# A change to a kernel

A Trainium2 kernel in raw Bass for eight cores. Each change is traced through the code before it is run; then its result is given, and at the end why.

## The inputs

From the reference program:

~~~python
kernel_name = 'mk_seq_preln_d1_jaxref_1024_4bc8af'
~~~

The reference program's inputs, by name, type and shape, before any split over the cores:

~~~text
L0_attn_x: float32 [4, 4096, 1024]
L0_attn_Wq: float32 [1024, 1024]
L0_attn_bq: float32 [1024]
L0_attn_Wk: float32 [1024, 1024]
L0_attn_bk: float32 [1024]
L0_attn_Wv: float32 [1024, 1024]
L0_attn_bv: float32 [1024]
L0_attn_Wo: float32 [1024, 1024]
L0_attn_bo: float32 [1024]
L0_ffn_wqkv: float32 [2, 1024, 1536]
L0_ffn_q_scale: float32 [2, 64]
L0_ffn_k_scale: float32 [2, 64]
L0_ffn_wo: float32 [2, 512, 1024]
L0_ffn_ln_g: float32 [2, 1024]
L0_ffn_ln_b: float32 [2, 1024]
L0_ffn_w1: float32 [2, 1024, 5460]
L0_ffn_b1: float32 [2, 5460]
L0_ffn_w2: float32 [2, 2730, 1024]
L0_ffn_b2: float32 [2, 1024]
~~~

## The kernel

This version passes the check below. Parts that the changes do not touch are left out, as marked.

~~~python
import numpy as np
import ml_dtypes
import contextlib
import dataclasses
import concourse.bass as bass
import concourse.mybir as mybir
from concourse.bass_utils import run_bass_kernel_spmd
from concourse.alu_op_type import AluOpType as OP
F32 = mybir.dt.float32
BF16 = mybir.dt.bfloat16
AF = mybir.ActivationFunctionType
AX = mybir.AxisListType.X
bfloat16 = ml_dtypes.bfloat16
B, T, DIM = 4, 4096, 1024
HEADS, HD = 8, 64
HID = 2730
NJ = 22
NEG = -30000.0
TINY = 1e-24
EPS = 1e-5
WIN = 2816
U0 = 508
NOWN = WIN - U0
HALF0 = 2308
NWT = WIN // 128
NXT = 32
GW = 384
NG = 6
RING = 1152
RW1 = 5
OTW = 392
T0 = (-508, 1280)
def kcol(u):
    return (u - 128) % RING
def vslot(u):
    return ((u - 128) % RING) // 128
@dataclasses.dataclass
class Step:
# ... lines 39 to 47 left out
    b0: int = 0
    b1: int = 0
    j0: int = 0
    j1: int = 0
@dataclasses.dataclass
class KvGroup:
# ... lines 54 to 56 left out
    qn: int
    qc: int
@dataclasses.dataclass
class AttTile:
# ... lines 61 to 65 left out
    nk: int
    qc: int
    mask: int
    mc: int
KVG = [KvGroup(0, 0, 128, 0, 0), KvGroup(0, 128, 384, 4, 0)]
# ... lines 71 to 74 left out
TILES = []
# ... lines 76 to 82 left out
NT = len(TILES)
GT = [[k for k in range(NT) if TILES[k].l == f // NG and TILES[k].g == f % NG] for f in range(2 * NG)]
GN = [sum(TILES[k].m for k in ks) for ks in GT]
def kv_jobs(kg):
    G = KVG[kg]
    return [(1, p) for p in range(4)] + ([(0, p) for p in range(4)] if G.qn else [])
# ... lines 89 to 97 left out
class Order:
    def __init__(self):
        self.steps, self.by, self.turn, self.count = [], {}, dict(a=0, t=0, v=0, b0=0, b1=0), {}
    def put(self, kind, **at):
        s = Step(kind, **at)
        s.n = self.count.get(kind, 0)
        self.count[kind] = s.n + 1
        holds = {"x": ("t" if s.i % 2 == 0 else "v",) if s.i < NWT else (), "f_tr": ("t",), "f_k": ("a",),
                 "f_v": ("a",), "f_r": ("a",), "f_a": ("a",), "f_b": ("a",), "os": ("a",), "ot": ("t",),
                 "ox2": ("b0", "b1"), "oy": ("v",), "kq": ("a",), "kr": ("t", "v"), "vp": ("a",), "S": ("a",),
                 "T": ("t",), "A": ("v",) if s.h == 0 else (), "wo": ("a",), "l2": ("a",), "w1": ("b0", "b1"),
                 "w2": ("b0",) if s.h == 0 else ("b1",), "xt": ("a",), "wx": ("a",)}.get(kind, ())
        if kind == "A" and s.h > 0:
            s.v = self.turn["v"] - 1
        for b in holds:
# ... lines 113 to 120 left out
            else:
                s.b1 = self.turn[b]
            self.turn[b] += 1
        self.steps.append(s)
# ... lines 125 to 171 left out
def kv_groups_of(f):
    return [0, 1, 2] if f == 0 else [8, 9] if f == 6 else [f + 2] if f < 6 else [f + 3]
# ... lines 174 to 190 left out
def a_part(f, left):
    out = []
    if f < 2 * NG:
        tail = []
        if f >= 0:
            at = GT[f][-1]
            tail = {0: [("wm", dict(i=at))], 2: [("l1", dict(i=at))], 4: [("ln", dict(i=at))],
                    5: [("l2", dict(i=at, g=f))]}
            if at + 1 < NT:
                tail[1] = [("xl", dict(i=at + 1))]
# ... lines 201 to 213 left out
    if f == NG:
        out += [("w2ld", dict(l=1)), ("b2ld", dict(l=1))]
    for j in range(NJ):
        n = NJ * f + j
        out.append(("w1", dict(l=f // NG, g=f, i=j)))
        if n + RW1 < 2 * NG * NJ:
            out.append(("w1l", dict(l=(n + RW1) // NJ // NG, i=n + RW1)))
    return out
def b_part(f):
# ... lines 223 to 225 left out
    slots = len(units) + 3 if units else 2 * (hi - lo)
    parts = [(n, j) for n in range(lo, hi) for j in range(NJ)]
    out, later, at_part, started = [], {}, 0, []
    if 0 <= nxt + 1 < 2 * NG:
# ... lines 230 to 234 left out
    def ffn(upto):
        nonlocal at_part
        while at_part < upto:
            n, j0 = parts[at_part]
            j1 = min(NJ, j0 + upto - at_part)
            if j0 == 0:
                if n + 2 < hi and not (n + 2 == hi - 1 and units):
# ... lines 242 to 247 left out
            else:
                out.append(("wp", dict(l=l, i=n, h=W2N[n][2], j0=j0, j1=j1)))
            if j1 == NJ:
                out.append(("we", dict(l=l, i=n)))
                out.append(("st", dict(l=l, i=n)))
# ... lines 253 to 255 left out
    def cast(n):
        return [("xc", dict(i=n)), ("xt", dict(i=n))]
    if nxt == 0:
        out.append(("xl", dict(i=0)))
    for k in range(slots):
# ... lines 261 to 278 left out
        if 0 <= k - 3 < len(units):
            at, h = units[k - 3]
            if h == HEADS - 1:
                out.append(("wo", dict(i=at)))
                if at != GT[nxt][-1]:
# ... lines 284 to 287 left out
                    later.setdefault(k + 2, []).append(("ln", dict(i=at)))
                    later.setdefault(k + 3, []).append(("l2", dict(i=at, g=nxt)))
                    if f >= 0 and at == GT[nxt][0]:
                        later.setdefault(k + 1, []).append(("rl", dict(i=hi - 1)))
# ... lines 292 to 297 left out
        for kind, at in piece:
# ... lines 299 to 304 left out
    for kind, at in part:
        o.put(kind, **at)
    for f in range(2 * NG):
        for kind, at in a_part(f, left):
            o.put(kind, **at)
        part, left = b_part(f)
        for kind, at in part:
# ... lines 312 to 314 left out
ORDER = whole_order()
STEPS, BY = ORDER.steps, ORDER.by
def key_pieces(tile):
    out, p, n = [], 0, 128 * tile.nk
    while p < n:
        w = min(n - p, RING - kcol(tile.k0 + p), 512 - p if p < 512 else n - p)
        out.append((p, kcol(tile.k0 + p), w))
        p += w
    return out
def mask_pieces(tile):
    if tile.mask == 4:
        return [(0, 128), (512, 128)]
    n = 128 * tile.nk
    return [(p, min(512, n - p)) for p in range(0, n, 512)]
def x2_no(i):
    return 16 * len([k for k in range(3, i + 1) if k % 8 == i % 8])
def xf_no(i):
    return 16 * len([k for k in range(3, i + 1) if k % 3 == i % 3])
def xin_no(i):
    return 16 * sum(3 if TILES[k].m == 4 else 2 for k in range(i % 2, i + 1, 2))
def v_last(l, g):
    of = [BY["vp", n].a for n in range(V0[KV0[l] + g + 1])]
    return [max(a for a in of if a % 2 == q) // 2 + 1 for q in range(2)]
def av_done(u):
    if u % HEADS == HEADS - 1:
        return 1, BY["A", u].v + 1
    return 0, 7 * (u // HEADS) + u % HEADS + 1
def _rotary_tables(t_abs):
# ... lines 343 to 348 left out
    sc = base[None, :] ** power[:, None]
    dup = lambda a: np.concatenate([a, a], axis=1)
    cos, sin, sc = dup(np.cos(fr)), dup(np.sin(fr)), dup(sc)
    sign = np.where(np.arange(HD) < 32, -1.0, 1.0)[None, :]
    tabs = [8.0 * cos * sc, 8.0 * sin * sc * sign, cos / sc, sin / sc * sign]
    return np.stack([np.tile(a.T, (2, 1)) for a in tabs], axis=1).astype(bfloat16)
def _masks(t0):
    r, c = np.arange(128)[:, None], np.arange(640)[None, :]
    out = []
    for i in range(5):
        bad = (c < r) | (c > r + 512) | (t0 + 128 * i + c < 0)
        out.append(np.where(bad, NEG, 0.0))
    q, k = U0 + np.arange(4)[:, None], 384 + np.arange(128)[None, :]
    mini = np.where((k > q) | (t0 + k < 0), NEG, 0.0)
    return np.concatenate(out, axis=1).astype(bfloat16), mini.astype(bfloat16)
# ... lines 364 to 385 left out
def _summary_columns(tok):
    out = np.zeros((NXT * 128, 64), np.float32)
    for r in range(NXT * 128):
        t = tok[r]
        if t == 0:
            out[r, 0] = 1.0
        elif 0 < t <= 4032:
            out[r, (t + 63) // 64] = 1.0 / 64
    return out.reshape(NXT, 128, 64).transpose(1, 0, 2).reshape(128, NXT * 64).astype(bfloat16)
def _prep_core(inp, b, s):
# ... lines 396 to 410 left out
    d = {
        "xs": xs.reshape(NXT, 128, DIM),
        "ind": _summary_columns(tok),
        "ident": np.eye(128, dtype=bfloat16),
        "blk1": (ii[:, None] // 64 == ii[None, :] // 64).astype(bfloat16),
        "swap": swap.astype(bfloat16),
# ... lines 417 to 428 left out
    for l in range(2):
# ... lines 430 to 432 left out
        d[f"qk{l}"] = np.ascontiguousarray(np.stack(
            [np.tile(np.asarray(inp[n][l]), 2) for n in ("L0_ffn_q_scale", "L0_ffn_k_scale")], axis=1))
        d[f"lgb{l}"] = np.concatenate([cols(inp["L0_ffn_ln_g"][l]), cols(inp["L0_ffn_ln_b"][l])], axis=1)
        w1, b1 = np.asarray(inp["L0_ffn_w1"][l]), np.asarray(inp["L0_ffn_b1"][l])
        pad = np.zeros((2, DIM, NJ * 128), np.float32)
        pad[0, :, :HID], pad[1, :, :HID] = w1[:, HID:], w1[:, :HID]
        d[f"w1_{l}"] = np.ascontiguousarray(
            pad.reshape(2, 8, 128, NJ, 128).transpose(3, 2, 0, 1, 4).reshape(NJ, 128, 2048))
        bp = np.zeros((2, NJ * 128), np.float32)
        bp[0, :HID], bp[1, :HID] = b1[HID:], b1[:HID]
        d[f"b1_{l}"] = np.concatenate([cols(bp[0]), cols(bp[1])], axis=1)
        w2 = np.zeros((NJ * 128, DIM), np.float32)
        w2[:HID] = np.asarray(inp["L0_ffn_w2"][l])
        d[f"w2_{l}"] = np.ascontiguousarray(w2.reshape(NJ, 128, DIM).transpose(1, 0, 2))
        d[f"b2_{l}"] = np.asarray(inp["L0_ffn_b2"][l]).reshape(1, DIM)
    return d
def build_program():
    nc = bass.Bass("TRN2", target_bir_lowering=False)
    es = contextlib.ExitStack()
    def din(name, shape, dt=F32):
        return nc.dram_tensor(name, list(shape), dt, kind="ExternalInput").ap()
    xs_d = din("xs", [NXT, 128, DIM])
    ind_d = din("ind", [128, NXT * 64], BF16)
    ident_d = din("ident", [128, 128], BF16)
    blk1_d = din("blk1", [128, 128], BF16)
    swap_d = din("swap", [128, 128], BF16)
# ... lines 459 to 471 left out
    qk_d = [din(f"qk{l}", [128, 2]) for l in range(2)]
    lgb_d = [din(f"lgb{l}", [128, 16]) for l in range(2)]
    w1_d = [din(f"w1_{l}", [NJ, 128, 2048]) for l in range(2)]
    b1_d = [din(f"b1_{l}", [128, 44]) for l in range(2)]
    w2_d = [din(f"w2_{l}", [128, NJ, DIM]) for l in range(2)]
    b2_d = [din(f"b2_{l}", [1, DIM]) for l in range(2)]
    out_d = nc.dram_tensor("out", [NOWN, DIM], F32, kind="ExternalOutput").ap()
    def dsp(name, shape, dt=F32):
        return nc.dram_tensor(name, list(shape), dt, kind="Internal").ap()
# ... lines 481 to 484 left out
    xT_d = [dsp(f"xT_sp{l}", [8, 128, WIN + 1], BF16) for l in range(2)]
    w1b_d = [dsp(f"w1b_sp{l}", [NJ, 128, 2048], BF16) for l in range(2)]
    w2b_d = dsp("w2b_sp", [128, NJ, DIM], BF16)
    def sem(name):
        return es.enter_context(nc.semaphore(name))
    with es:
        def sbt(name, shape, dt, at=es):
            return at.enter_context(nc.sbuf_tensor(name, list(shape), dt))[:]
        ident = sbt("identb", [128, 128], BF16)
        blk1 = sbt("blk1b", [128, 128], BF16)
        swapm = sbt("swapb", [128, 128], BF16)
# ... lines 496 to 500 left out
        qk = [sbt(f"qkb{l}", [128, 2], F32) for l in range(2)]
        lgb = [sbt(f"lgbb{l}", [128, 16], F32) for l in range(2)]
        b1 = [sbt(f"b1b{l}", [128, 44], F32) for l in range(2)]
        sta = sbt("sta", [128, 16], F32)
        bst = sbt("bst", [128, 24], F32)
# ... lines 506 to 537 left out
        e1.close()
        w2s = sbt("w2s", [128, NJ * DIM], BF16)
        kr = sbt("kring", [128, 4 * RING], BF16)
        vr = sbt("vring", [128, 9 * 512], BF16)
# ... lines 542 to 553 left out
        xin = [sbt(f"xin{i}", [128, DIM], F32) for i in range(2)]
        hn = sbt("hn", [128, DIM], BF16)
        hT = sbt("hT", [128, 8 * 388], BF16)
        ms = sbt("ms", [128, NJ * 388], BF16)
        gl = [sbt(f"gl{i}", [128, 388], BF16) for i in range(2)]
        w1r = [sbt(f"w1r{i}", [128, 2048], BF16) for i in range(RW1)]
        rs = [sbt(f"rs{i}", [128, 512], F32) for i in range(4)]
        x2l = [sbt(f"x2l{i}", [128, 512], F32) for i in range(2)]
        x1b = [sbt(f"x1b{i}", [128, 512], BF16) for i in range(2)]
        x1t = [sbt(f"x1t{i}", [128, 512], BF16) for i in range(2)]
        b2b = sbt("b2b", [128, DIM], F32)
        xtl = x2l[0][0:1, :]
        pg = es.enter_context(nc.psum_tensor("pg", [128, 1024], F32))[:]
        pa = [es.enter_context(nc.psum_tensor(f"pa{i}", [128, 1024], F32))[:] for i in range(2)]
        ptb = es.enter_context(nc.psum_tensor("pt", [128, 1024], BF16))[:]
        pv = es.enter_context(nc.psum_tensor("pv", [128, 512], F32))[:]
        ptf, pvb = ptb.bitcast(F32), pv.bitcast(BF16)
        pab = [pa[i].bitcast(BF16) for i in range(2)]
        full_a, free_a = [sem("full_a0"), sem("full_a1")], [sem("free_a0"), sem("free_a1")]
        full_t, free_t = sem("full_t"), sem("free_t")
        full_v, free_v = sem("full_v"), sem("free_v")
        full_b = [sem("full_b0"), sem("full_b1")]
        free_b = [sem("free_b0"), sem("free_b1")]
        s_c0, s_c1, s_zf = sem("const_first"), sem("const"), sem("zero_fill")
        s_x = [sem(f"x_in{i}") for i in range(6)]
        s_fw = [sem(f"fold_w{i}") for i in range(4)]
        s_mk = [sem(f"mask_rows{i}") for i in range(6)]
        s_xo = [sem(f"xo_in{i}") for i in range(8)]
        s_x2s = [sem(f"x2_out{i}") for i in range(8)]
        s_xfs = [sem(f"xf_out{i}") for i in range(3)]
        s_arow = sem("bias_row")
        s_xts = [sem(f"xT_out{i}") for i in range(2)]
        s_w1c = [sem(f"w1_cast{i}") for i in range(8)]
        s_w1c1 = sem("w1_cast_second")
        s_wq, s_wo, s_w2, s_b2 = sem("wqkv_in"), sem("wo_in"), sem("w2_in"), sem("b2_in")
        s_w1 = [sem(f"w1_in{i}") for i in range(RW1)]
        s_w2c, s_w2b = sem("w2_cast_second"), sem("w2_in_second")
        s_xtl, s_tw, s_tail = sem("tail_in"), sem("tail_add"), sem("tail_out")
        s_xT, s_rot = sem("xT_in"), sem("rot_in")
        s_xin = [sem(f"xin_in{i}") for i in range(2)]
        s_ms = [sem(f"mid_out{i}") for i in range(2)]
        s_rl = [sem(f"rs_in{i}") for i in range(4)]
        s_x2l = [sem(f"x2_in{i}") for i in range(2)]
        s_rst = [sem(f"rs_out{i}") for i in range(4)]
        s_x1s = [sem(f"x1T_out{i}") for i in range(2)]
        s_init = sem("init")
        s_st, s_ln, s_rstd, s_xn, s_pi = (sem(nm) for nm in ("x_stat", "x_ln", "x_rstd", "x_norm", "x_sum"))
        s_sumd, s_suma = sem("summ_dve"), sem("summ_act")
        s_ra, s_oe, s_on = sem("xo_bias"), sem("o_exp"), sem("o_norm")
        s_ost, s_oln, s_ors, s_oap, s_ozc, s_oc = (sem(nm) for nm in (
            "o_stat", "o_ln", "o_rstd", "o_apply", "o_edge", "o_cast"))
        s_ph = sem("phase")
        s_kd, s_rnd = sem("k_done"), sem("rn_done")
        s_mx, s_nrm, s_av = sem("s_max"), sem("s_norm"), sem("av_done")
        s_lst, s_lln, s_lrs, s_lap = (sem(nm) for nm in ("h_stat", "h_ln", "h_rstd", "h_apply"))
        s_rad0, s_rad, s_xc = sem("rs_b2"), sem("rs_add"), sem("x1_cast")
        def slot_a(a):
            return pa[a % 2], a // 2
        N_C0, N_C1 = 2, 16
        def mask_of(tile, p, w):
            if tile.mask == 5:
                return minit[0:4, p:p + w]
            lo = 640 * tile.mask + tile.mc + p
            return maskt[:, lo:lo + w]
        def own(u):
            return u - U0
        def sync_program(sy):
            sy.dma_start(out=ident, in_=ident_d).then_inc(s_c0, 16)
            sy.dma_start(out=xr[0], in_=xs_d[0]).then_inc(s_x[0], 16)
            sy.dma_start(out=ind, in_=ind_d).then_inc(s_c0, 16)
            for s in STEPS:
                k, i, n, l = s.kind, s.i, s.n, s.l
                if k == "x":
                    if 0 < i < 5:
                        sy.dma_start(out=xr[i], in_=xs_d[i]).then_inc(s_x[i], 16)
                    j = i + 5
                    if j < NXT:
                        if j >= 6:
                            sy.wait_ge(s_xn, j - 5)
                        sy.dma_start(out=xr[j % 6], in_=xs_d[j]).then_inc(s_x[j % 6], 16)
                    if i == 8:
                        for dst, src in ((blk1, blk1_d), (swapm, swap_d), (maskt, masks_d), (minit, mini_d), (zc, zc_d),
                                         (oleft, oleft_d), (qk[0], qk_d[0]), (qk[1], qk_d[1]), (lgb[0], lgb_d[0]),
                                         (lgb[1], lgb_d[1]), (b1[0], b1_d[0]), (b1[1], b1_d[1]), (bqf, bq_d),
                                         (bkf, bk_d), (bvf, bv_d), (bob, bo_d[0:1, :].partition_broadcast(128))):
                            sy.dma_start(out=dst, in_=src).then_inc(s_c1, 16)
                        sy.dma_start(out=xT_d[0][:, :, 0:1].rearrange("c p u -> p c u"),
                                     in_=zerob_d[:, :, 0:1], allow_slow_non_contiguous=True).then_inc(s_zf, 16)
                        sy.dma_start(out=xT_d[1][:, :, 384:509].rearrange("c p u -> p c u"),
                                     in_=zerob_d).then_inc(s_zf, 16)
                elif k == "ph":
                    sy.wait_ge(s_ph, i + 1)
                elif k == "oxl":
                    if i == 0:
                        for old in (BY["f_k", 0].a, BY["f_v", 0].a):
                            sy.wait_ge(full_a[old % 2], old // 2 + 1)
                    if i >= 8:
                        sy.wait_ge(s_oap, i - 7)
# ... lines 652 to 663 left out
                elif k == "w1l":
                    if i >= RW1:
                        sy.wait_ge(full_b[1], BY["w1", i - RW1].b1 + 1)
                    j = i % NJ
                    if l == 0:
                        sy.wait_ge(s_w1c[j // 3], 16)
# ... lines 670 to 672 left out
                elif k == "kvl":
                    G = KVG[s.g]
# ... lines 675 to 694 left out
                elif k == "xl":
                    X = TILES[i]
# ... lines 697 to 722 left out
                elif k == "w2ld" and l == 1:
                    sy.wait_ge(full_b[1], BY["w2", W2N0[NG] - 1].b1 + 1)
                    sy.wait_ge(s_w2c, 128)
                    for c in range(2):
# ... lines 727 to 729 left out
                elif k == "rl":
                    f, at, hf = W2N[i]
                    X = TILES[at]
# ... lines 733 to 745 left out
                elif k == "rx":
                    f, at, hf = W2N[i]
                    X = TILES[at]
# ... lines 749 to 754 left out
        def gpsimd_program(gp):
            gp.memset(eps, EPS)
            gp.memset(tiny, TINY).then_inc(s_init, 1)
            for s in STEPS:
# ... lines 759 to 768 left out
                elif k == "ph":
# ... lines 770 to 773 left out
                    for q in range(2):
                        gp.wait_ge(s_xts[q], 16 * (NWT // 2))
                    gp.memset(phc, 0.0).then_inc(s_ph, 1)
                elif k == "wqld":
                    if l == 0:
# ... lines 779 to 793 left out
                elif k == "w1c":
                    j0, j1 = 3 * i, min(3 * i + 3, NJ)
                    gp.dma_start(out=w1b_d[l][j0:j1], in_=w1_d[l][j0:j1]).then_inc(s_w1c[i] if l == 0 else s_w1c1, 16)
                elif k == "w2c":
                    j0, j1 = 3 * i, min(3 * i + 3, NJ)
                    gp.dma_start(out=w2b_d[:, j0:j1, :], in_=w2_d[1][:, j0:j1, :]).then_inc(s_w2c, 16)
                elif k == "ora":
# ... lines 801 to 818 left out
                elif k == "wm":
                    X, W = TILES[i], BY["wo", i]
# ... lines 821 to 844 left out
                elif k == "st":
                    f, at, hf = W2N[i]
                    X, W = TILES[at], BY["w2", i]
                    gp.wait_ge(free_b[hf], (W.b1 if hf else W.b0) + 1)
                    dst = x1_d if X.l == 0 else out_d
                    gp.dma_start(out=dst[own(X.q0):own(X.q0) + X.m, 512 * hf:512 * hf + 512],
                                 in_=rs[i % 4][0:X.m, :]).then_inc(s_rst[i % 4], 16)
                elif k == "xt":
                    f, at, hf = W2N[i]
                    X = TILES[at]
# ... lines 855 to 861 left out
        def tensor_program(t):
            t.wait_ge(s_c0, 16 * N_C0)
            for s in STEPS:
                k, i, n, l = s.kind, s.i, s.n, s.l
                ps, a = slot_a(s.a)
                if k == "x":
                    t.wait_ge(s_xn, i + 1)
                    if i < NWT:
# ... lines 870 to 873 left out
                        for c in range(8):
                            mm = t.transpose(dst[:, 128 * c:128 * c + 128], xn[i % 4][:, 128 * c:128 * c + 128], ident)
                        mm.then_inc(full, 1)
                    for hf in range(2):
# ... lines 878 to 880 left out
                elif k == "f_tr":
# ... lines 882 to 884 left out
                    for c in range(8):
                        mm = t.transpose(ptb[:, 64 * c:64 * c + 64], summ[0:64, 128 * c:128 * c + 128],
                                         ident[0:64, 0:64])
                    mm.then_inc(full_t, 1)
                elif k in ("f_k", "f_v"):
# ... lines 890 to 922 left out
                elif k == "ph":
                    t.wait_ge(s_ph, i + 1)
                elif k == "os":
                    if i == 0:
# ... lines 927 to 941 left out
                elif k == "ot":
                    t.wait_ge(s_on, i + 1)
                    t.wait_ge(free_t, s.t)
                    for c in range(8):
                        mm = t.transpose(ptb[:, 128 * c:128 * c + 128], po[i % 3][:, 128 * c:128 * c + 128], ident)
                    mm.then_inc(full_t, 1)
                elif k == "ox2":
                    t.wait_ge(free_t, BY["ot", i].t + 1)
                    for hf in range(2):
                        turn = s.b1 if hf else s.b0
                        if turn > 0:
                            t.wait_ge(free_b[hf], turn)
                        for c in range(8):
                            mm = t.matmul(pg[:, 512 * hf:512 * hf + 512], pto[i % 2][:, 128 * c:128 * c + 128],
                                          Bw[:, DIM * c + 512 * hf:DIM * c + 512 * hf + 512],
                                          start=(c == 0), stop=(c == 7))
                        mm.then_inc(full_b[hf], 1)
                elif k == "oy":
                    t.wait_ge(s_oc, i + 1)
                    t.wait_ge(free_v, s.v)
                    for c in range(8):
                        mm = t.transpose(pvb[:, 128 * c:128 * c + 128], xfb[i % 2][:, 128 * c:128 * c + 128], ident)
                    mm.then_inc(full_v, 1)
                elif k == "kq":
                    G = KVG[s.g]
# ... lines 967 to 976 left out
                elif k == "kr":
                    J, G = BY["kq", n], KVG[s.g]
# ... lines 979 to 990 left out
                elif k == "S":
# ... lines 992 to 995 left out
                    t.wait_ge(free_a[s.a % 2], a)
                    q0 = 388 * (h // 2) + (X.qc if X.m == 128 else 0)
                    for p, kc, w in key_pieces(X):
                        kc += RING * (h // 2)
                        t.matmul(ps[0:X.m, p:p + w], qb[ro:ro + 64, q0:q0 + X.m], kr[ro:ro + 64, kc:kc + w],
                                 start=(p % 512 == 0), stop=False, tile_position=(ro, 0))
                    for p, w in mask_pieces(X):
                        mm = t.matmul(ps[0:X.m, p:p + w], ident[0:X.m, 0:X.m], mask_of(X, p, w),
                                      start=False, stop=True)
                    mm.then_inc(full_a[s.a % 2], 1)
                elif k == "T":
                    X = TILES[i]
                    t.wait_ge(s_nrm, n + 1)
                    t.wait_ge(free_t, s.t)
                    for j in range(X.nk):
                        mm = t.transpose(ptb[:, 128 * j:128 * j + X.m], pr[n % 3][0:X.m, 128 * j:128 * j + 128],
                                         ident[0:X.m, 0:X.m])
                    mm.then_inc(full_t, 1)
                elif k == "A":
                    X, h = TILES[i], s.h
                    ro = 64 * (h % 2)
                    t.wait_ge(free_t, BY["T", n].t + 1)
                    if h == 0:
                        for q, no in enumerate(v_last(X.l, X.g)):
                            t.wait_ge(free_a[q], no)
                        t.wait_ge(free_v, s.v)
                    for j in range(X.nk):
                        v0 = 512 * vslot(X.k0 + 128 * j) + 64 * h
                        mm = t.matmul(pv[ro:ro + 64, 128 * (h // 2):128 * (h // 2) + X.m], vr[:, v0:v0 + 64],
                                      pT[n % 2][:, 128 * j:128 * j + X.m], start=(j == 0), stop=(j == X.nk - 1),
                                      tile_position=(0, ro))
                    if h == HEADS - 1:
                        mm.then_inc(full_v, 1)
                    else:
                        mm.then_inc(s_av, 1)
                elif k == "wo":
                    X, V = TILES[i], BY["A", HEADS * i]
                    t.wait_ge(free_v, V.v + 1)
                    t.wait_ge(s_wo, 16 * (X.l + 1))
                    t.wait_ge(free_a[s.a % 2], a)
                    for hf in range(2):
                        for p in range(4):
                            c0 = OTW * p + X.qc + 1 - hf
                            mm = t.matmul(ps[0:X.m, 512 * hf:512 * hf + 512], oT[:, c0:c0 + X.m],
                                          wo[:, DIM * p + 512 * hf:DIM * p + 512 * hf + 512],
                                          start=(p == 0), stop=(p == 3))
                    mm.then_inc(full_a[s.a % 2], 1)
                elif k == "wx":
                    t.wait_ge(free_a[s.a % 2], a)
                    for p in range(4):
                        c0 = OTW * p + 4 + GW
                        mm = t.matmul(ps[0:1, 0:512], oT[:, c0:c0 + 1], wo[:, DIM * p + 512:DIM * p + 1024],
                                      start=(p == 0), stop=(p == 3))
                    mm.then_inc(full_a[s.a % 2], 1)
                elif k == "l2":
                    X = TILES[i]
                    t.wait_ge(s_lap, i + 1)
                    t.wait_ge(free_a[s.a % 2], a)
                    pb = pab[s.a % 2]
                    for c in range(8):
                        mm = t.transpose(pb[:, 128 * c:128 * c + X.m], hn[0:X.m, 128 * c:128 * c + 128],
                                         ident[0:X.m, 0:X.m])
                    mm.then_inc(full_a[s.a % 2], 1)
                elif k == "w1":
                    w = GN[s.g]
                    c0 = 0 if TILES[GT[s.g][0]].m == 4 else 4
                    t.wait_ge(s_w1[n % RW1], 16 * (n // RW1 + 1))
                    if i == 0:
                        old = BY["l2", GT[s.g][-1]].a
                        t.wait_ge(free_a[old % 2], old // 2 + 1)
                    for q in range(2):
                        turn = s.b1 if q else s.b0
                        t.wait_ge(free_b[q], turn)
                        for c in range(8):
                            mm = t.matmul(pg[:, 512 * q:512 * q + w], w1r[n % RW1][:, 1024 * q + 128 * c:1024 * q + 128 * c + 128],
                                          hT[:, 388 * c + c0:388 * c + c0 + w], start=(c == 0), stop=(c == 7))
                        mm.then_inc(full_b[q], 1)
                elif k in ("w2", "wp"):
                    f, at, hf = W2N[i]
                    X = TILES[at]
                    q0 = X.qc
                    if k == "w2" and i == W2N0[f]:
                        t.wait_ge(free_b[1], BY["w1", NJ * f + NJ - 1].b1 + 1)
                        t.wait_ge(s_w2b if l else s_w2, 32)
                    if k == "w2":
                        t.wait_ge(free_b[hf], s.b1 if hf else s.b0)
                    for j in range(s.j0, s.j1):
                        mm = t.matmul(pg[0:X.m, 512 * hf:512 * hf + 512], ms[:, 388 * j + q0:388 * j + q0 + X.m],
                                      w2s[:, DIM * j + 512 * hf:DIM * j + 512 * hf + 512],
                                      start=(j == 0), stop=(j == NJ - 1))
                    if s.j1 == NJ:
                        mm.then_inc(full_b[hf], 1)
                elif k == "xt":
                    f, at, hf = W2N[i]
                    m = TILES[at].m
                    t.wait_ge(s_xc, i + 1)
                    t.wait_ge(free_a[s.a % 2], a)
                    pb = pab[s.a % 2]
                    for c in range(4):
                        mm = t.transpose(pb[:, 128 * c:128 * c + m], x1b[i % 2][0:m, 128 * c:128 * c + 128],
                                         ident[0:m, 0:m])
                    mm.then_inc(full_a[s.a % 2], 1)
        def scalar_program(sc):
            def rstd(st, m, ln_sem, ln_no, done):
                sc.activation(out=st[0:m, 2:3], in_=st[0:m, 1:2], func=AF.Ln, bias=eps[0:m, :]).then_inc(ln_sem, 1)
                sc.wait_ge(ln_sem, ln_no)
                sc.activation(out=st[0:m, 3:4], in_=st[0:m, 2:3], func=AF.Exp, scale=-0.5).then_inc(done, 1)
            sc.preload_act_table_set("natural_log_exp_and_others")
            sc.wait_ge(s_init, 1)
            gelu_set = False
            for s in STEPS:
                k, i, n, l = s.kind, s.i, s.n, s.l
                ps, a = slot_a(s.a)
                if gelu_set and k in ("kr", "S", "l1"):
                    sc.preload_act_table_set("natural_log_exp_and_others")
                    gelu_set = False
                if not gelu_set and k == "w1":
                    sc.preload_act_table_set("gelu_and_others")
                    gelu_set = True
# ... lines 1115 to 1117 left out
                elif k == "xe":
                    X = BY["x", i]
# ... lines 1120 to 1128 left out
                elif k == "f_v":
                    sc.wait_ge(s_c1, 16 * N_C1)
                    sc.wait_ge(full_a[s.a % 2], a + 1)
                    for p in range(8):
                        for hh in (0, 64):
                            ev = sc.activation(out=VTb[hh:hh + 64, 128 * p + hh:128 * p + hh + 64],
                                               in_=ps[hh:hh + 64, 64 * p:64 * p + 64], func=AF.Identity,
                                               bias=bvf[hh:hh + 64, p:p + 1])
                    ev.then_inc(free_a[s.a % 2], 1)
                elif k in ("f_a", "f_b") and i % 2 == 0:
                    sc.wait_ge(full_a[s.a % 2], a + 1)
                    dst = Aw if k == "f_a" else Bw
                    sc.copy(out=dst[:, DIM * i:DIM * i + DIM], in_=ps).then_inc(free_a[s.a % 2], 1)
                elif k == "ph":
                    sc.wait_ge(s_ph, i + 1)
                elif k == "oe":
                    S = BY["os", i].a
                    sc.wait_ge(free_a[S % 2], S // 2 + 1)
                    if i >= 3:
                        sc.wait_ge(full_t, BY["ot", i - 3].t + 1)
                    sc.activation(out=po[i % 3], in_=se[i % 2], func=AF.Exp).then_inc(s_oe, 1)
                elif k == "ot":
                    sc.wait_ge(full_t, s.t + 1)
                    if i >= 2:
                        sc.wait_ge(full_b[1], BY["ox2", i - 2].b1 + 1)
                    sc.copy(out=pto[i % 2], in_=ptb).then_inc(free_t, 1)
                elif k == "or":
# ... lines 1156 to 1167 left out
                elif k == "kq":
                    G = KVG[s.g]
                    w = G.wd if s.h else G.qn
                    sc.wait_ge(full_a[s.a % 2], a + 1)
                    if n >= 2:
                        sc.wait_ge(full_t, BY["kr", n - 2].t + 1)
                        sc.wait_ge(s_kd, n - 1)
                    sc.activation(out=sq[n % 2][:, 0:w], in_=ps[:, 0:w], func=AF.Square)
                    sc.activation(out=raw[n % 2][:, 0:w], in_=ps[:, 0:w], func=AF.Identity,
                                  scale=qk[G.l][:, s.h:s.h + 1]).then_inc(free_a[s.a % 2], 1)
                elif k == "kr":
                    G = KVG[s.g]
                    w = G.wd if s.h else G.qn
                    sc.wait_ge(full_t, s.t + 1)
                    if n >= 2:
                        sc.wait_ge(s_kd, n - 1)
                    sc.activation(out=rn[n % 2][:, 0:w], in_=ptf[:, 0:w], func=AF.Ln, bias=tiny).then_inc(free_t, 1)
                    sc.wait_ge(free_t, s.t + 1)
                    sc.activation(out=rn[n % 2][:, 0:w], in_=rn[n % 2][:, 0:w], func=AF.Exp,
                                  scale=-0.5).then_inc(s_rnd, 1)
                elif k == "vp":
                    sc.wait_ge(full_a[s.a % 2], a + 1)
                    v0 = 512 * vslot(KVG[s.g].u0 + 128 * i)
                    sc.copy(out=vr[:, v0:v0 + 512], in_=ps[:, 0:512]).then_inc(free_a[s.a % 2], 1)
                elif k == "S":
                    X = TILES[i]
                    m, w = X.m, 128 * X.nk
                    sc.wait_ge(s_mx, n + 1)
                    if n >= 3:
                        sc.wait_ge(full_t, BY["T", n - 3].t + 1)
                    sc.activation(out=pr[n % 3][0:m, 0:w], in_=ps[0:m, 0:w], func=AF.Exp,
                                  bias=ng[0:m, n % 4:n % 4 + 1],
                                  accum_out=ng[0:m, 4 + n % 4:5 + n % 4]).then_inc(free_a[s.a % 2], 1)
                elif k == "C" and n % 2 == 0:
                    X = TILES[i]
                    sc.wait_ge(full_t, BY["T", n].t + 1)
                    if n >= 2:
                        which, no = av_done(n - 2)
                        sc.wait_ge(full_v if which else s_av, no)
                    pick = lambda tt: tt.rearrange("p (j q) -> p j q", q=128)[:, 0:X.nk, 0:X.m]
                    sc.copy(out=pick(pT[0]), in_=pick(ptb)).then_inc(free_t, 1)
                elif k == "l1":
                    m = TILES[i].m
                    sc.wait_ge(s_lst, i + 1)
                    rstd(sta[:, 4 * (i % 4):4 * (i % 4) + 4], m, s_lln, i + 1, s_lrs)
                elif k == "w1":
                    w = GN[s.g]
                    sc.wait_ge(full_b[0], s.b0 + 1)
                    if n >= 2:
                        sc.wait_ge(free_b[1], BY["w1", n - 2].b1 + 1)
                    sc.activation(out=gl[n % 2][:, 0:w], in_=pg[:, 0:w], func=AF.Gelu,
                                  bias=b1[l][:, i:i + 1]).then_inc(free_b[0], 1)
                elif k == "xc":
                    f, at, hf = W2N[i]
                    m, W = TILES[at].m, BY["w2", i]
                    sc.wait_ge(free_b[hf], (W.b1 if hf else W.b0) + 1)
                    if i >= 2:
                        old = BY["xt", i - 2].a
                        sc.wait_ge(full_a[old % 2], old // 2 + 1)
                    sc.copy(out=x1b[i % 2][0:m, :], in_=rs[i % 4][0:m, :]).then_inc(s_xc, 1)
                elif k == "xt":
                    f, at, hf = W2N[i]
                    m = TILES[at].m
                    sc.wait_ge(full_a[s.a % 2], a + 1)
                    if i >= 2:
                        sc.wait_ge(s_x1s[i % 2], 16 * (i // 2))
                    pick = lambda tt: tt.rearrange("p (c u) -> p c u", u=128)[:, 0:4, 0:m]
                    sc.copy(out=pick(x1t[i % 2]), in_=pick(pab[s.a % 2])).then_inc(free_a[s.a % 2], 1)
        def vector_program(v):
            def stats(first, second, st, done, m=128):
                v.bn_stats(out=bst[0:m, 0:6], in_=first)
                v.bn_stats(out=bst[0:m, 6:12], in_=second)
                v.drain()
                v.bn_aggr(out=st[0:m, 0:2], in_=bst[0:m, 0:12].rearrange("p (k s) -> p k s", k=2)).then_inc(done, 1)
            heads = lambda tt: tt.rearrange("p (h c) -> p h c", c=64)
            per_head = lambda col: col.unsqueeze(2).broadcast_to([128, 16, 64])
            v.memset(KTb, 0.0)
            v.memset(VTb, 0.0)
            for s in STEPS:
                k, i, n, l = s.kind, s.i, s.n, s.l
                ps, a = slot_a(s.a)
                if k == "x":
                    v.wait_ge(s_x[i % 6], 16 * (i // 6 + 1))
                    if i >= 4:
                        v.wait_ge(s_xn, i - 3)
                    x = xr[i % 6]
                    if i > 0:
                        v.wait_ge(s_st, i)
                    stats(x[:, 0:512], x[:, 512:1024], sta[:, 4 * (i % 4):4 * (i % 4) + 4], s_st)
                elif k == "xa":
                    st = sta[:, 4 * (i % 4):4 * (i % 4) + 4]
                    v.wait_ge(s_rstd, i + 1)
                    if i >= 4:
                        v.wait_ge(s_pi, i - 3)
                    v.tensor_scalar(out=xn[i % 4], in0=xr[i % 6], scalar1=st[:, 0:1], scalar2=st[:, 3:4],
                                    op0=OP.subtract, op1=OP.mult).then_inc(s_xn, 1)
                elif k == "f_sum":
                    v.wait_ge(s_pi, NXT)
                    v.tensor_copy(out=summ[:, 0:512], in_=pg[0:64, 0:512]).then_inc(s_sumd, 1)
# ... lines 1267 to 1271 left out
                elif k == "f_k":
                    v.wait_ge(full_a[s.a % 2], a + 1)
                    for p in range(8):
                        for hh in (0, 64):
                            ev = v.tensor_scalar(out=KTb[hh:hh + 64, 128 * p + hh:128 * p + hh + 64],
                                                 in0=ps[hh:hh + 64, 64 * p:64 * p + 64],
                                                 scalar1=bkf[hh:hh + 64, p:p + 1], scalar2=0.125,
                                                 op0=OP.add, op1=OP.mult)
                    ev.then_inc(free_a[s.a % 2], 1)
                elif k == "f_r":
                    v.wait_ge(full_a[s.a % 2], a + 1)
# ... lines 1283 to 1288 left out
                elif k == "ph":
                    v.wait_ge(s_ph, i + 1)
                elif k == "os":
                    nm = nmo[:, 64 * (i % 2):64 * (i % 2) + 16]
# ... lines 1293 to 1322 left out
                elif k == "ox2":
                    v.wait_ge(s_ra, i + 1)
                    x = x2r[i % 8]
                    for hf in range(2):
                        v.wait_ge(full_b[hf], (s.b1 if hf else s.b0) + 1)
                        v.tensor_tensor(out=x[:, 512 * hf:512 * hf + 512], in0=pg[:, 512 * hf:512 * hf + 512],
                                        in1=x[:, 512 * hf:512 * hf + 512], op=OP.add).then_inc(free_b[hf], 1)
# ... lines 1330 to 1333 left out
                elif k == "kr":
                    J, G = BY["kq", n], KVG[s.g]
# ... lines 1336 to 1351 left out
                    else:
                        qc = 388 * i + (G.qc if G.qn == GW else 0)
                        dst = qb[:, qc:qc + w]
                    v.tensor_tensor(out=dst, in0=A, in1=rn[n % 2][:, 0:w], op=OP.mult).then_inc(s_kd, 1)
                elif k == "S":
                    X = TILES[i]
# ... lines 1358 to 1361 left out
                elif k == "N":
                    X = TILES[i]
                    m, w = X.m, 128 * X.nk
                    rz = ng[0:m, 8 + n % 4:9 + n % 4]
                    S = BY["S", n].a
# ... lines 1367 to 1371 left out
                elif k == "C" and n % 2 == 1:
                    X = TILES[i]
# ... lines 1374 to 1379 left out
                elif k == "wo":
                    X, V = TILES[i], BY["A", HEADS * i]
                    v.wait_ge(full_v, V.v + 1)
                    if n > 0:
                        old = BY["wo", n - 1].a
                        v.wait_ge(full_a[old % 2], old // 2 + 1)
                    oc = oT.rearrange("p (j u) -> p j u", u=OTW)
                    if i == 0:
                        v.memset(oc[:, :, 0:1], 0.0)
                    if X.qc == 4 and X.g > 0:
                        v.tensor_copy(out=oc[:, :, 4:5], in_=oc[:, :, 4 + GW:5 + GW])
                    v.tensor_copy(out=oc[:, :, 1 + X.qc:1 + X.qc + X.m],
                                  in_=pv.rearrange("p (j q) -> p j q", q=128)[:, :, 0:X.m]).then_inc(free_v, 1)
                elif k == "wm":
                    X, W = TILES[i], BY["wo", i]
                    pw = slot_a(W.a)[0]
                    v.wait_ge(full_a[W.a % 2], W.a // 2 + 1)
                    v.wait_ge(s_xin[i % 2], xin_no(i))
                    v.tensor_tensor(out=xin[i % 2][0:X.m, :], in0=pw[0:X.m, :], in1=xin[i % 2][0:X.m, :],
                                    op=OP.add).then_inc(free_a[W.a % 2], 1)
                elif k == "wx":
                    v.wait_ge(full_a[s.a % 2], a + 1)
                    v.wait_ge(s_xtl, 16 * (l + 1))
                    v.tensor_tensor(out=xtl, in0=ps[0:1, 0:512], in1=xtl, op=OP.add).then_inc(s_tw, 1)
                    v.wait_ge(s_tw, l + 1)
                    v.memset(phc, 0.0).then_inc(free_a[s.a % 2], 1)
                elif k == "l1":
                    m, W = TILES[i].m, BY["wo", i]
                    v.wait_ge(free_a[W.a % 2], W.a // 2 + 1)
                    if i > 0:
                        v.wait_ge(s_lst, i)
                    if i >= 4:
                        v.wait_ge(s_lap, i - 3)
                    stats(xin[i % 2][0:m, 0:512], xin[i % 2][0:m, 512:1024], sta[:, 4 * (i % 4):4 * (i % 4) + 4],
                          s_lst, m)
                elif k == "ln":
                    m, st = TILES[i].m, sta[:, 4 * (i % 4):4 * (i % 4) + 4]
                    v.wait_ge(s_lrs, i + 1)
                    if i > 0:
                        old = BY["l2", i - 1].a
                        v.wait_ge(full_a[old % 2], old // 2 + 1)
                    v.tensor_scalar(out=hn[0:m, :], in0=xin[i % 2][0:m, :], scalar1=st[0:m, 0:1], scalar2=st[0:m, 3:4],
                                    op0=OP.subtract, op1=OP.mult).then_inc(s_lap, 1)
                elif k == "l2":
                    X = TILES[i]
                    qc = X.qc
                    v.wait_ge(full_a[s.a % 2], a + 1)
                    if s.g > 0:
                        v.wait_ge(full_b[1], BY["w1", NJ * s.g - 1].b1 + 1)
                    for c in range(8):
                        ev = v.tensor_scalar(out=hT[:, 388 * c + qc:388 * c + qc + X.m],
                                             in0=pab[s.a % 2][:, 128 * c:128 * c + X.m], scalar1=lgb[X.l][:, c:c + 1],
                                             scalar2=lgb[X.l][:, 8 + c:9 + c], op0=OP.mult, op1=OP.add)
                    ev.then_inc(free_a[s.a % 2], 1)
                elif k == "w1":
                    w = GN[s.g]
                    v.wait_ge(free_b[0], s.b0 + 1)
                    v.wait_ge(full_b[1], s.b1 + 1)
                    c0 = 388 * i + (0 if TILES[GT[s.g][0]].m == 4 else 4)
                    v.scalar_tensor_tensor(out=ms[:, c0:c0 + w], in0=pg[:, 512:512 + w],
                                           scalar=b1[l][:, NJ + i:NJ + i + 1], in1=gl[n % 2][:, 0:w],
                                           op0=OP.add, op1=OP.mult).then_inc(free_b[1], 1)
                elif k == "we":
                    f, at, hf = W2N[i]
                    m, W = TILES[at].m, BY["w2", i]
                    v.wait_ge(full_b[hf], (W.b1 if hf else W.b0) + 1)
                    v.wait_ge(s_rad, i + 1)
                    v.tensor_tensor(out=rs[i % 4][0:m, :], in0=pg[0:m, 512 * hf:512 * hf + 512],
                                    in1=rs[i % 4][0:m, :], op=OP.add).then_inc(free_b[hf], 1)
        with nc.Block() as block:
            block.sync(sync_program)
            block.gpsimd(gpsimd_program)
            block.tensor(tensor_program)
            block.scalar(scalar_program)
            block.vector(vector_program)
    return nc
def core_slice(o, c):
    if c % 2 == 0:
        return o, c // 2, slice(0, HALF0)
    return o[HALF0 - U0 - T0[1] :], c // 2, slice(HALF0, T)
def kernel(**inputs):
    nc = build_program()
    in_maps = [_prep_core(inputs, c // 2, c % 2) for c in range(8)]
    res = run_bass_kernel_spmd(nc, in_maps, core_ids=list(range(8)))
    out = np.zeros((B, T, DIM), np.float32)
    for c in range(8):
        rows, b, place = core_slice(res.results[c]["out"], c)
        out[b, place, :] = rows
    return out
~~~

## The check

Each version is built for the chip and then run in the instruction-level simulator with its race detector on. The run must end, and the outputs must be finite and agree with the reference within bounds. A version can fail by a data race, a semaphore race, a deadlock, NaN or inf, wrong values, a read of memory that it has not written, or a refusal by the build. The simulator fills memory that was never written with NaN and refuses most reads of bytes that still belong to an earlier tile.

## Change 1, to the kernel above

~~~diff
--- before.py
+++ after.py
@@ -602,7 +602,7 @@
         s_ra, s_oe, s_on = sem("xo_bias"), sem("o_exp"), sem("o_norm")
         s_ost, s_oln, s_ors, s_oap, s_ozc, s_oc = (sem(nm) for nm in (
             "o_stat", "o_ln", "o_rstd", "o_apply", "o_edge", "o_cast"))
-        s_ph = sem("phase")
+        s_ph, s_hT = sem("phase"), sem("hT_half")
         s_kd, s_rnd = sem("k_done"), sem("rn_done")
         s_mx, s_nrm, s_av = sem("s_max"), sem("s_norm"), sem("av_done")
         s_lst, s_lln, s_lrs, s_lap = (sem(nm) for nm in ("h_stat", "h_ln", "h_rstd", "h_apply"))
@@ -1053,8 +1053,8 @@
                     t.wait_ge(free_a[s.a % 2], a)
                     pb = pab[s.a % 2]
                     for c in range(8):
-                        mm = t.transpose(pb[:, 128 * c:128 * c + X.m], hn[0:X.m, 128 * c:128 * c + 128],
-                                         ident[0:X.m, 0:X.m])
+                        at = 128 * c + 512 * (c // 4)
+                        mm = t.transpose(pb[:, at:at + X.m], hn[0:X.m, 128 * c:128 * c + 128], ident[0:X.m, 0:X.m])
                     mm.then_inc(full_a[s.a % 2], 1)
                 elif k == "w1":
                     w = GN[s.g]
@@ -1217,6 +1217,19 @@
                         sc.wait_ge(free_b[1], BY["w1", n - 2].b1 + 1)
                     sc.activation(out=gl[n % 2][:, 0:w], in_=pg[:, 0:w], func=AF.Gelu,
                                   bias=b1[l][:, i:i + 1]).then_inc(free_b[0], 1)
+                elif k == "l2":
+                    X = TILES[i]
+                    qc = X.qc
+                    sc.wait_ge(full_a[s.a % 2], a + 1)
+                    if s.g > 0:
+                        sc.wait_ge(full_b[1], BY["w1", NJ * s.g - 1].b1 + 1)
+                    for c in range(4, 8):
+                        if c == 7:
+                            sc.wait_ge(s_hT, i + 1)
+                        ev = sc.activation(out=hT[:, 388 * c + qc:388 * c + qc + X.m],
+                                           in_=pab[s.a % 2][:, 512 + 128 * c:512 + 128 * c + X.m], func=AF.Identity,
+                                           scale=lgb[X.l][:, c:c + 1], bias=lgb[X.l][:, 8 + c:9 + c])
+                    ev.then_inc(free_a[s.a % 2], 1)
                 elif k == "xc":
                     f, at, hf = W2N[i]
                     m, W = TILES[at].m, BY["w2", i]
@@ -1426,11 +1439,11 @@
                     v.wait_ge(full_a[s.a % 2], a + 1)
                     if s.g > 0:
                         v.wait_ge(full_b[1], BY["w1", NJ * s.g - 1].b1 + 1)
-                    for c in range(8):
+                    for c in range(4):
                         ev = v.tensor_scalar(out=hT[:, 388 * c + qc:388 * c + qc + X.m],
                                              in0=pab[s.a % 2][:, 128 * c:128 * c + X.m], scalar1=lgb[X.l][:, c:c + 1],
                                              scalar2=lgb[X.l][:, 8 + c:9 + c], op0=OP.mult, op1=OP.add)
-                    ev.then_inc(free_a[s.a % 2], 1)
+                    ev.then_inc(s_hT, 1)
                 elif k == "w1":
                     w = GN[s.g]
                     v.wait_ge(free_b[0], s.b0 + 1)
~~~

### Trace

1. The hunks in order.
 - Semaphores: `s_ph, s_hT = sem("phase"), sem("hT_half")` adds one semaphore.
 - Tensor `l2`: transposes c = 0..3 stay at bf16 columns 0, 128, 256, 384 of `pb`. Transposes c = 4..7 move to `128*c + 512`, that is 1024, 1152, 1280, 1408.
 - Scalar: a new `l2` branch evacuates c = 4..7 into `hT` with Identity, scale and bias. It waits on `s_hT` before c = 7 and increments `free_a` on c = 7.
 - Vector `l2`: the loop is cut to c = 0..3, and its last instruction increments `s_hT` in place of `free_a`.

2. PSUM geometry. Does the new offset stay inside the tensor, and does every transpose stay in one bank? `pa[i]` is [128, 1024] fp32, 4096 bytes per partition, which is two 2 KiB banks, so `pab[i]` has 2048 bf16 columns. Chunks 0..3 use bytes 0 to 1023 of the first bank. Chunk 4 starts at byte 2048, exactly the second bank, and chunk 7 with m = 128 ends at column 1536, byte 3072. The scalar read `512 + 128 * c` gives 1024, 1152, 1280, 1408 for c = 4..7, equal to the write offsets. Vector reads 128c for c = 0..3, also equal. With a four-row tile, each write and each read covers four columns at the same starts.

3. Bank collision. ScalarE and VectorE now work on one `pa` slot at the same time. The Trainium skill's PSUM page says two engines on one bank and quadrant collide, and different banks do not. Vector touches the first bank, Scalar the second. Both begin after `wait_ge(full_a[s.a % 2], a + 1)`, incremented by the eighth transpose, and the page says PE matmuls complete in program order. So neither reader overlaps the writer.

4. Release of the slot. Can Tensor refill the slot while Vector is still reading its first bank? The refill at slot a+2 waits for `free_a[s.a % 2]` to reach a//2 + 1. That increment sits on Scalar's c = 7 activation, issued after `sc.wait_ge(s_hT, i + 1)`, and `s_hT` is raised by Vector's c = 3 instruction on completion. The page on PSUM calls the ScalarE and VectorE queues strict FIFO, so the last of the four carries the earlier three, as `ev.then_inc` on the last of several evacuations already does in `f_k` and `f_v`. The chain Vector, `s_hT`, Scalar, `free_a`, Tensor closes this.

5. Semaphore counts. `free_a` still gains exactly one per `l2` step: Vector's increment is gone and Scalar's replaces it. Could an increment from another engine for the same parity overtake? Slot a+2 is filled only after a is freed, so its evacuator cannot increment earlier. `s_hT` is incremented by Vector alone, once per `l2`. Tile 0 gives 1, tile 1 gives 2, tile NT−1 gives NT, and Scalar waits for 1, 2, NT. The index i as an ordinal is also how `s_lap` is used at `t.wait_ge(s_lap, i + 1)`. If Vector runs one tile ahead, the count is larger and the >= wait still means tile i is complete.

6. Readers of `hT`. At i == 0, `w1` waits only for the last `l2` of the group: `t.wait_ge(free_a[old % 2], old // 2 + 1)`. An earlier tile of the group may have used the other parity, whose count is not waited for here. Do its Scalar chunks 4..7 stay covered? Scalar runs `l2` steps in order, so the last tile's c = 7 follows every earlier Scalar write to `hT`. Before it came `s_hT >= i + 1`, so Vector's last c = 3 follows every earlier Vector write. Both halves of all tiles are covered by the one wait.

7. Overwriting `hT` for the next group. Vector's guard does not hold Scalar back. The new branch has `sc.wait_ge(full_b[1], BY["w1", NJ * s.g - 1].b1 + 1)` for s.g > 0. For g = 1 that names `w1` number 21, the last of group 0; for g = 6 number 131; for g = 11 number 241. In `w1` the q = 1 matmuls come last on Tensor, so reaching that count means all `hT` reads of the preceding group are finished. For group 0 there is no earlier reader.

8. Deadlock. Scalar now stands in `l2` until Tensor and Vector reach it. Tensor's `l2` waits for `s_lap` from `ln`, whose `s_lrs` comes from Scalar's `l1`. In `b_part`, `ln` is set at k+2 and `l2` at k+3; in the `a_part` tail the keys run l1 2, ln 4, l2 5. `l1` precedes those by the same scheme, though part of it is left out. Scalar's `l1` therefore lies ahead of its `l2` wait. Vector's `l2` waits only for Tensor's same step and an earlier `w1`. Does any printed Vector wait before `l2` need a later Scalar step? `w1` needs Scalar's same-step Gelu, `S` and `N` refer to their own or earlier numbers, and `we` needs gpsimd's `s_rad` and `full_b`. Every edge runs to an earlier step, or within the step Tensor to Vector to Scalar, so no cycle appears.

9. Scalar operands and tables. `lgb` is [128, 2×8] fp32, and scale and bias are [128, 1] columns c and 8 + c, matching Vector's `scalar1` and `scalar2` with mult and add. Who orders the load of `lgb` for Scalar? It is among the sixteen `s_c1` transfers, and Scalar's earlier `f_v` waits `16 * N_C1`. Identity belongs in any active set: the skill's ScalarE page lists identity/copy as filler in every set, so the absence of `l2` from the set-switch test costs nothing. The read is bf16 PSUM and the write bf16 SBUF, which ScalarE may do.

10. Later matmuls in the slot. `S`, `wo` and the others open each 512-column bank with `start`, so second-bank transposes leave no stale accumulation. `wx` and `vp` use the first bank alone. Semaphore use rises by one to about 125.

11. Values. Scale then bias on chunk c gives the same affine result as before, apart from rounding; all eight chunks are written once. No SBUF is added, and the second bank is written by transposes before Scalar reads it.

12. Forecast: a pass. The riskiest new access is Scalar's concurrent read of the `pa` slot with release by Scalar alone. It is closed by the second-bank offset `512 + 128 * c` and by `sc.wait_ge(s_hT, i + 1)` ahead of the `free_a` increment.

Verdict before the run: it passes the check (chance of passing: 92 in 100).

### Result

The version passed the check. It also gave the right result on a Trainium2 chip.

## Why change 1 passed

A near version failed with a data race:

~~~text
PsumBankConflict: PSUM bank conflict (core 0): DVE READ(pa1) and the earlier Activation READ(pa1) both use PSUM bank 4, partitions 0-31, and nothing orders them: the earlier instruction is Activation instruction #353 and engine DVE is only synchronized with Activation instructions through #351.
Prior Instruction I-20549 : ACT Activation out=[dt.bfloat16@hT_set+1552:[[3104, 128], [1, 4]]] in=[dt.bfloat16@pa1_set+512:[[2048, 128], [1, 4]], dt.float32@lgbb0_set+12:[[16, 128], [1, 1]], dt.float32@lgbb0_set+4:[[16, 128], [1, 1]], 0] func=ActivationFunctionType.Identity 
[cut]
~~~

From that version to this one:

~~~diff
--- before.py
+++ after.py
@@ -1054,6 +1054,6 @@
                     pb = pab[s.a % 2]
                     for c in range(8):
-                        mm = t.transpose(pb[:, 128 * c:128 * c + X.m], hn[0:X.m, 128 * c:128 * c + 128],
-                                         ident[0:X.m, 0:X.m])
+                        at = 128 * c + 512 * (c // 4)
+                        mm = t.transpose(pb[:, at:at + X.m], hn[0:X.m, 128 * c:128 * c + 128], ident[0:X.m, 0:X.m])
                     mm.then_inc(full_a[s.a % 2], 1)
                 elif k == "w1":
@@ -1228,5 +1228,5 @@
                             sc.wait_ge(s_hT, i + 1)
                         ev = sc.activation(out=hT[:, 388 * c + qc:388 * c + qc + X.m],
-                                           in_=pab[s.a % 2][:, 128 * c:128 * c + X.m], func=AF.Identity,
+                                           in_=pab[s.a % 2][:, 512 + 128 * c:512 + 128 * c + X.m], func=AF.Identity,
                                            scale=lgb[X.l][:, c:c + 1], bias=lgb[X.l][:, 8 + c:9 + c])
                     ev.then_inc(free_a[s.a % 2], 1)
~~~

Splitting the evacuation of `l2` makes ScalarE and VectorE read one `pa` slot at the same time. After the shared wait on `full_a`, nothing orders Vector's chunks 0 to 3 against Scalar's chunks 4 to 6. `sc.wait_ge(s_hT, i + 1)` stands only before c = 7. What keeps this safe is the layout: `at = 128 * c + 512 * (c // 4)` puts chunk 4 at bf16 column 1024, byte 2048, which is the second 2 KiB bank. Scalar reads it there with `512 + 128 * c`, while Vector stays in bytes 0 to 1023 of the first bank.

The near version kept all eight chunks at `128 * c`. Chunks 4 to 7 then filled bytes 1024 to 2047, still the first bank. Its message shows the Scalar read at `pa1_set+512`, which is chunk 4, beside a DVE read of `pa1`, both in bank 4, partitions 0-31, unordered. The columns were disjoint, and both accesses were reads.

The deciding rule is on the Trainium skill's PSUM page, and the message applies it: two engines on one bank and quadrant conflict, reads against reads included, even at disjoint columns. The order of release, Vector to `s_hT` to Scalar to `free_a`, is the same in both versions.

The trace in hindsight. The forecast was right. Steps 2 and 3 decided it: the second-bank offset, recounted as columns 1024, 1152, 1280 and 1408, and the same-bank rule.

Step 8's closing summary, "within the step Tensor to Vector to Scalar", is false as a general rule: in `w1` Vector waits for Scalar at `v.wait_ge(free_b[0], s.b0 + 1)`, and in `wo` Tensor waits for Vector at `t.wait_ge(free_v, V.v + 1)`. The order holds for `l2` itself, and these other edges close no cycle.

Step 8 rested partly on left-out lines: the `l1` placement in `b_part`, and several Vector and Scalar branches. Step 9 relied on the earlier `f_v` wait `sc.wait_ge(s_c1, 16 * N_C1)`, which is printed. The result settles the deadlock doubt for this schedule, and the chip run gave the right result with the Identity activation and without a table switch at `l2`.

To carry over. When a PSUM evacuation is split between ScalarE and VectorE without ordering, compute the byte range each engine reads and check that the two fall in different 2 KiB banks (or quadrants); disjoint columns of one bank are not enough, even for two reads.
